# Rescheduling the staging and splitting of the FFN weights across the pipeline steps, and moving the bias transpose into the first step

A Trainium2 kernel in raw Bass, reviewed for correctness before it was run.

## The reference

~~~python
import numpy as np
import jax
import jax.numpy as jnp
def _softmax(x, axis=-1):
    return jax.nn.softmax(x, axis=axis)
def _gelu(x):
    return jax.nn.gelu(x, approximate=True)
def _silu(x):
    return jax.nn.silu(x)
def _sigmoid(x):
    return jax.nn.sigmoid(x)
def _layernorm(x, axis=-1, eps=1e-05):
    m = jnp.mean(x, axis=axis, keepdims=True)
    v = jnp.var(x, axis=axis, keepdims=True)
    return (x - m) / jnp.sqrt(v + eps)
def _scatter_add(tgt, idx, src, axis=0):
    return tgt.at[idx].add(src)
def _segment_sum(src, seg, n):
    return jax.ops.segment_sum(src, seg, n)
kernel_name = 'mk_adj_ffn_d1_adj_r2_e3c1ee'
def setup_inputs(seed: int=0):
    np.random.seed(seed)
    _w = jnp.asarray
    def _rec_inputs():
        import jax
        import jax.numpy as jnp
        _gk = jax.random.key(seed)
        x = -0.0002928 + 1 * jax.random.normal(jax.random.fold_in(_gk, 1), (16, 512, 128), jnp.float32)
        _w = (1.0 + jnp.arange(512, dtype=jnp.float32)) ** (-0.5)
        _w = _w / _w.mean()
        _pij = jnp.clip(0.00390625 * _w[:, None] * _w[None, :], 0.0, 1.0)
        _a = jax.random.uniform(jax.random.fold_in(_gk, 2), (16, 512, 512)) < _pij
        _af = _a.astype(jnp.float32)
        _af = _af * jax.random.uniform(jax.random.fold_in(_gk, 3), (16, 512, 512), jnp.float32, 0.05, 0.999995)
        adj = _af
        return (x, adj)
    x, adj = _rec_inputs()
    def _L0_gnn_setup():
        import jax, jax.numpy as jnp
        import numpy as np
        B, N, D = (4, 2048, 128)
        DENSITY = 0.02
        key = jax.random.key(seed)
        kx, ka1, ka2, kwt, kbt, kwh, kth = jax.random.split(key, 7)
        x = jax.random.normal(kx, (B, N, D), dtype=jnp.float32)
        mask = jax.random.uniform(ka1, (B, N, N)) < DENSITY
        vals = jax.random.uniform(ka2, (B, N, N), dtype=jnp.float32)
        adj = jnp.where(mask, vals, 0.0).astype(jnp.float32)
        s = 0.02
        W_t = s * jax.random.normal(kwt, (D, D), dtype=jnp.float32)
        b_t = s * jax.random.normal(kbt, (D,), dtype=jnp.float32)
        W_h = s * jax.random.normal(kwh, (D, D), dtype=jnp.float32)
        theta = s * jax.random.normal(kth, (D, D), dtype=jnp.float32)
        return {'x': x, 'adj': adj, 'W_t': W_t, 'b_t': b_t, 'W_h': W_h, 'theta': theta}
    _L0_gnn_all = _L0_gnn_setup()
    _L0_gnn_in = {k: v for k, v in _L0_gnn_all.items() if k in ('W_t', 'b_t', 'W_h', 'theta')}
    del _L0_gnn_all
    def _L0_ffn_setup():
        import jax, jax.numpy as jnp
        import numpy as np
        B, S, D, F, E, K = (8, 1024, 128, 512, 8, 2)
        key = jax.random.key(seed)
        ks = jax.random.split(key, 10)
        s = 0.02
        return {'x': jax.random.normal(ks[0], (B, S, D), dtype=jnp.float32), 'Wr': jax.random.normal(ks[1], (D, E), dtype=jnp.float32) * s, 'W1s': jax.random.normal(ks[2], (D, F), dtype=jnp.float32) * s, 'b1s': jnp.zeros((F,), dtype=jnp.float32), 'W2s': jax.random.normal(ks[3], (F, D), dtype=jnp.float32) * s, 'b2s': jnp.zeros((D,), dtype=jnp.float32), 'W1p': jax.random.normal(ks[4], (E, D, F), dtype=jnp.float32) * s, 'b1p': jnp.zeros((E, F), dtype=jnp.float32), 'W2p': jax.random.normal(ks[5], (E, F, D), dtype=jnp.float32) * s, 'b2p': jnp.zeros((E, D), dtype=jnp.float32)}
    _L0_ffn_all = _L0_ffn_setup()
    _L0_ffn_in = {k: v for k, v in _L0_ffn_all.items() if k in ('Wr', 'W1s', 'b1s', 'W2s', 'b2s', 'W1p', 'b1p', 'W2p', 'b2p')}
    del _L0_ffn_all
    return {'x': x, 'adj': adj, 'L0_gnn_W_t': _L0_gnn_in['W_t'], 'L0_gnn_b_t': _L0_gnn_in['b_t'], 'L0_gnn_W_h': _L0_gnn_in['W_h'], 'L0_gnn_theta': _L0_gnn_in['theta'], 'L0_ffn_Wr': _L0_ffn_in['Wr'], 'L0_ffn_W1s': _L0_ffn_in['W1s'], 'L0_ffn_b1s': _L0_ffn_in['b1s'], 'L0_ffn_W2s': _L0_ffn_in['W2s'], 'L0_ffn_b2s': _L0_ffn_in['b2s'], 'L0_ffn_W1p': _L0_ffn_in['W1p'], 'L0_ffn_b1p': _L0_ffn_in['b1p'], 'L0_ffn_W2p': _L0_ffn_in['W2p'], 'L0_ffn_b2p': _L0_ffn_in['b2p']}
def reference(x, adj, L0_gnn_W_t, L0_gnn_b_t, L0_gnn_W_h, L0_gnn_theta, L0_ffn_Wr, L0_ffn_W1s, L0_ffn_b1s, L0_ffn_W2s, L0_ffn_b2s, L0_ffn_W1p, L0_ffn_b1p, L0_ffn_W2p, L0_ffn_b2p):
    import jax
    import jax.numpy as jnp
    def _L0_gnn_ref(x, adj, W_t, b_t, W_h, theta):
        import jax, jax.numpy as jnp
        import numpy as np
        B, N, D = (4, 2048, 128)
        DENSITY = 0.02
        in_degrees = jnp.sum(adj, axis=-1)
        norm = jnp.power(in_degrees + 1e-06, -0.5)[..., None]
        f_hom = jnp.einsum('bnd,de->bne', x, theta) * norm
        f_hom = jnp.einsum('bnm,bmd->bnd', adj, f_hom) * norm
        f_het = jnp.einsum('bnd,de->bne', x, W_h)
        gate = jax.nn.sigmoid(jnp.einsum('bnd,de->bne', x, W_t) + b_t)
        out = gate * f_hom + (1.0 - gate) * f_het
        return jax.nn.elu(out)
    def _L0_ffn_ref(x, Wr, W1s, b1s, W2s, b2s, W1p, b1p, W2p, b2p):
        import jax, jax.numpy as jnp
        import numpy as np
        B, S, D, F, E, K = (8, 1024, 128, 512, 8, 2)
        gelu = lambda t: jax.nn.gelu(t, approximate=False)
        shared = gelu(x @ W1s + b1s) @ W2s + b2s
        rw = jax.nn.softmax(x @ Wr, axis=-1)
        topw, topi = jax.lax.top_k(rw, K)
        topw = topw / jnp.sum(topw, axis=-1, keepdims=True)
        mask = jnp.sum(jax.nn.one_hot(topi, E, dtype=topw.dtype) * topw[..., None], axis=-2)
        h = gelu(jnp.einsum('bsd,edf->bsef', x, W1p) + b1p)
        priv = jnp.einsum('bsef,efd->bsed', h, W2p) + b2p
        routed = jnp.einsum('bsed,bse->bsd', priv, mask)
        return shared + routed
    x = x + _L0_gnn_ref(_layernorm(x, axis=-1), adj, L0_gnn_W_t, L0_gnn_b_t, L0_gnn_W_h, L0_gnn_theta)
    x = x + _L0_ffn_ref(_layernorm(x, axis=-1), L0_ffn_Wr, L0_ffn_W1s, L0_ffn_b1s, L0_ffn_W2s, L0_ffn_b2s, L0_ffn_W1p, L0_ffn_b1p, L0_ffn_W2p, L0_ffn_b2p)
    return x
_drawn_inputs = setup_inputs
def setup_inputs(seed=0):
    import zlib
    import numpy as np
    out = dict(_drawn_inputs(seed))
    spreads = {'L0_ffn_b1s': (0.0, 0.8),
     'L0_ffn_b2s': (0.0, 0.8),
     'L0_ffn_b1p': (0.0, 0.8),
     'L0_ffn_b2p': (0.0, 2.0)}
    factors = {'L0_gnn_b_t': 5.716,
     'L0_gnn_W_h': 8.0,
     'L0_ffn_Wr': 8.0,
     'L0_ffn_W1s': 8.0,
     'L0_ffn_W2s': 8.0,
     'L0_ffn_W1p': 8.0,
     'L0_ffn_W2p': 8.0}
    for name, (base, spread) in spreads.items():
        noise = np.random.default_rng([zlib.crc32(name.encode()), seed]).standard_normal(out[name].shape)
        drawn = base * np.exp(spread * noise) if base else spread * noise
        out[name] = jnp.asarray(drawn.astype(out[name].dtype))
    for name, factor in factors.items():
        out[name] = (out[name] * factor).astype(out[name].dtype)
    return out
~~~

## The kernel before

This version passed the check below.

Parts that the change does not touch are left out, as marked.

~~~python
from contextlib import ExitStack
import concourse.bass as bass
from concourse import mybir
ALU = mybir.AluOpType
ACT = mybir.ActivationFunctionType
AX = mybir.AxisListType
F32 = mybir.dt.float32
F16 = mybir.dt.float16
I32 = mybir.dt.int32
P = 128
WS = 64.0
BLK = 256
GROUP_BATCHES = (10, 6)
GROUPS = len(GROUP_BATCHES)
RING = 11
AHEAD = 6
EARLY = 6
ACC = 4
BIG = 1.0e30
LN_EPS, DEG_EPS = 1e-5, 1e-6
HET = 5
MIX_HOM, MIX_OUT, MIX_ELU, MIX_X2, MIX_STATS, MIX = 4, 5, 6, 7, 8, 9
R_MASK, R_GAP, R_RANK_READ, R_IDX, ROUTE = 12, 13, 16, 19, 22
def build(nc, x, adj, W_t, b_t, W_h, theta, Wr, W1s, b1s, W2s, b2s, W1p, b1p, W2p, b2p, out):
    NB, S, D = x.shape
    T = S // P
    F = W1s.shape[1]
    FC = F // P
    E = Wr.shape[1]
    assert D == P and S == 512 and F == 512 and E == 8 and NB == sum(GROUP_BATCHES) and NB % 2 == EARLY % 2 == 0
    FIRST = [sum(GROUP_BATCHES[:g]) for g in range(GROUPS + 1)]
    REG = NB * S + BLK
    NBLKS = [(2 * n * S - E) // BLK + E for n in GROUP_BATCHES]
    NBLKS = [n + n % 2 for n in NBLKS]
    BLK0 = [sum(NBLKS[:g]) for g in range(GROUPS + 1)]
    NK, MOST = sum(NBLKS), max(NBLKS)
    BG = max(GROUP_BATCHES)
    PADROW = E * REG
    MAXB = BG * S // BLK
    rows = nc.dram_tensor("expert_rows", (PADROW + BLK, 2 * D), F16, kind="Internal").ap()
    ys = [nc.dram_tensor(f"expert_out{g}", (NBLKS[g] * BLK, D), F32, kind="Internal").ap() for g in range(GROUPS)]
    xc_dram = nc.dram_tensor("xn2_t", (NB * P, 2 * S), F16, kind="Internal").ap()
    with ExitStack() as ctx:
        def sb(name, shape, dt=F32):
            return ctx.enter_context(nc.sbuf_tensor(name, shape, dt))
        def sem(name):
            return ctx.enter_context(nc.semaphore(name))
        def sem2(name):
            return [sem(name + "_even"), sem(name + "_odd")]
        ps = ctx.enter_context(nc.psum_tensor("ps", [P, 8, 512], F32))
        ident = sb("ident", [P, P])
        ident16 = sb("ident16", [P, P], F16)
        before = sb("before", [P, P], F16)
# ... lines 54 to 69 left out
        w2 = sb("w2", [P, E + 1, FC, 2, D], F16)
        b1_rows = sb("b1_rows", [P, P])
        b1 = sb("b1", [P, (E + 1) * FC])
        b2 = sb("b2", [P, E, D])
# ... lines 74 to 91 left out
        xc = sb("xc", [P, 2, 2, S], F16)
        r_top = sb("r_top", [P, 2, T])
        r_ne = sb("r_ne", [P, T, E])
        r_cand = sb("r_cand", [P, T, E])
        r_idx = sb("r_idx", [P, T])
        r_l2 = sb("r_l2", [P, T, E])
        r_mask = sb("r_mask", [P, 2, T, E], F16)
        r_red = sb("r_red", [P, E])
        prefix = sb("prefix", [P, 2, E], F16)
        r_gap = sb("r_gap", [P, T])
        r_exp = sb("r_exp", [P, T])
        r_sum = sb("r_sum", [P, T])
        r_pos = sb("r_pos", [P, T, E])
        r_prod = sb("r_prod", [P, 2 * T, E])
        kp = sb("kp", [P, 2, 80])
        idx = sb("idx", [P, 2, 2 * T], I32)
        keep = sb("keep", [P, NB, 80])
        x2_all = sb("x2_all", [P, NB, T * D])
        t_sum = sb("t_sum", [P, GROUPS, E])
        t_own = sb("t_own", [P, GROUPS, E], F16)
        t_cnt = sb("t_cnt", [P, GROUPS, E])
        t_first = sb("t_first", [P, GROUPS + 1, E])
        t_cmp = sb("t_cmp", [P, E, MAXB])
        t_nblk = sb("t_nblk", [P, E])
        t_low = sb("t_low", [P, E, E])
        t_start = sb("t_start", [P, E])
        t_end = sb("t_end", [P, E])
        t_delta = sb("t_delta", [P, GROUPS, E])
        t_past_all = sb("t_past", [P, MOST, E])
        t_eraw_all = sb("t_eraw", [P, MOST])
        t_used_all = sb("t_used", [P, MOST])
        t_off_all = sb("t_off", [P, MOST])
        t_row_all = sb("t_row", [P, MOST])
        tab_e = sb("tab_e", [P, NK], I32)
        tab_four = sb("tab_four", [P, NK], I32)
        t_ef = sb("t_ef", [P, NK + 4])
        t_pair = sb("t_pair", [P, NK + 2])
        tab_row = sb("tab_row", [P, NK], I32)
        tab_pad = sb("tab_pad", [P, E], I32)
        y_prod_all = sb("y_prod", [P, BG * 2 * T, E])
        y_off_all = sb("y_off", [P, BG * 2 * T])
        y_idx = sb("y_idx", [P, GROUPS, BG * 2 * T], I32)
        h_sb = adj_sb
        h_hi = sb("h_hi", [P, 2, FC, 512], F16)
        h_lo = sb("h_lo", [P, 2, FC, 512], F16)
        deg_junk = h_hi[:, 0]
        rows_sb = sb("rows_sb", [P, 2, 2, 2 * D], F16)
        xb = sb("xb", [P, 2, 2, BLK], F16)
        y_sb = sb("y_sb", [P, 2, 2, D])
        y_half = sb("y_half", [P, 2, 2, D])
        xcb = sb("xcb", [P, 2, 2, S], F16)
        yg = work[:, 0:RING * 2 * T * D].rearrange("p (r j d) -> p r j d", r=RING, d=D)
        wb = sb("wb", [P, 2, 2 * T])
        acc = sb("acc", [P, ACC, T * D])
        const_in, bias_in, w_in = sem("const_in"), sem("bias_in"), sem2("w_in")
        const_made, w_high, w_low, setup_v = sem("const_made"), sem("w_high"), sem("w_low"), sem("setup_v")
        b1_turned, b1_out, pad_zeroed, empty_zeroed = sem("b1_turned"), sem("b1_out"), sem("pad_zeroed"), sem("empty_zeroed")
        x_in, adj_in, res_in = sem2("x_in"), sem2("adj_in"), sem2("res_in")
        x2_read, bt_cut = sem("x2_read"), sem("bt_cut")
        x2_saved, xc_saved, keep_saved, scattered = sem2("x2_saved"), sem2("xc_saved"), sem2("keep_saved"), sem2("scattered")
        stats1, eps1, rsq1, xn_done, deg_done = sem("stats1"), sem("eps1"), sem("rsq1"), sem("xn_done"), sem("deg_done")
        adj_turned, adj_out, xn_turned, xn_out = sem("adj_turned"), sem("adj_out"), sem("xn_turned"), sem("xn_out")
        proj_done, th_done, het_done, hom_done, mix, elu_min, elu_exp = (
            sem("proj_done"), sem("th_done"), sem("het_done"), sem("hom_done"), sem("mix"), sem("elu_min"), sem("elu_exp"))
        eps2, rsq2, xn2_done, high_done, low_done = sem("eps2"), sem("rsq2"), sem("xn2_done"), sem("high_done"), sem("low_done")
        xc_turned, xc_out, logits_done, gap_exp, rank_done, route, rows_go = (
            sem("xc_turned"), sem("xc_out"), sem("logits_done"), sem("gap_exp"), sem("rank_done"), sem("route"), sem("rows_go"))
        counted, count_done, pad_rows, tables, indices = sem("counted"), sem("count_done"), sem("pad_rows"), sem("tables"), sem("indices")
        rows_in, y_saved, rows_turned, xb_out = sem2("rows_in"), sem2("y_saved"), sem("rows_turned"), sem("xb_out")
        up_done, h_done, split_hi, split_done, down_done, y_part, y_done = (
            sem("up_done"), sem("h_done"), sem("split_hi"), sem("split_done"), sem("down_done"), sem("y_part"), sem("y_done"))
        xcb_in, out_saved, gathered = sem2("xcb_in"), [sem(f"out_saved{r}") for r in range(ACC)], [sem(f"gathered{r}") for r in range(RING)]
        sh_up, sh_h, sh_split, sh_down, sh_comb, sh_add, wb_done = (
            sem("sh_up"), sem("sh_h"), sem("sh_split"), sem("sh_down"), sem("sh_comb"), sem("sh_add"), sem("wb_done"))
        TABLES = 11
        def back(half, par, n):
            q = (par - n) % 2
            h = half + (par - n - q) // 2
            return 2 * h + q, h, q
        def known(b):
            return isinstance(b, int)
        def parts(b):
            return [not (known(b) and not 0 <= b - n < NB) for n in range(5)]
        def steps(eng, body):
            for half in (0, 1):
                body(half)
            with eng.Fori(2, NB // 2 - 1) as half:
                body(half)
            for half in range(NB // 2 - 1, NB // 2 + 2):
                body(half)
        def adds(i):
            half = GROUP_BATCHES[0] // 2
            if i < half:
                return range(2 * i, 2 * i + 2)
            return range(i + half, i + half + 1 if i < NB - EARLY - 1 else NB)
        def cut_in(step):
            first = 2 * (step - (NB - 1))
            return [n for n in (first, first + 1) if 0 <= n <= E and known(step)]
        def cut_order(n):
            return (n - 1) % (E + 1)
        block = ctx.enter_context(nc.Block())
        @block.sync
        def _(sp):
            def x_load(b, turn, p):
                if not (known(b) and b < 2):
                    sp.wait_ge(xn_done, b - 1)
                sp.dma_start(xin[:, p], x[bass.ds(b, 1)].rearrange("a (t p) d -> p (a t) d", p=P)).then_inc(x_in[p], 16)
            def adj_load(b, turn, p):
                if not (known(b) and b < 2):
                    sp.wait_ge(adj_turned, T * (b - 1))
                    sp.wait_ge(deg_done, b - 1)
                sp.dma_start(adj_sb[:, p], adj[bass.ds(b, 1)].rearrange("a (t p) m -> p (a t) m", p=P)).then_inc(adj_in[p], 16)
            def residual_load(b, turn, p):
                if not (known(b) and b < 2):
                    sp.wait_ge(xn2_done, b - 1)
                    sp.sem_inc(x2_read, 1)
                    sp.wait_ge(x2_saved[p], 16 * turn)
                sp.dma_start(x2[:, p], x[bass.ds(b, 1)].rearrange("a (t p) d -> p (a t) d", p=P)).then_inc(res_in[p], 16)
            def x2_save(b, turn, p):
                sp.wait_ge(mix, MIX * b + MIX_X2)
                sp.dma_start(x2_all[:, bass.ds(b, 1), :], x2[:, p].rearrange("p t d -> p (t d)")).then_inc(x2_saved[p], 16)
            def xc_save(b, turn, p):
                sp.wait_ge(xc_out, b + 1)
                sp.dma_start(xc_dram[bass.ds(b * P, P), :], xc[:, p].rearrange("p h s -> p (h s)")).then_inc(xc_saved[p], 16)
            def keep_save(b, turn, p):
                sp.wait_ge(route, ROUTE * (b + 1))
                sp.dma_start(keep[:, bass.ds(b, 1), :], kp[:, p]).then_inc(keep_saved[p], 16)
            def body(half):
                for par in range(2):
                    b = back(half, par, 0)[0]
                    s0, s1, s2, s3, s4 = parts(b)
                    ahead = parts(back(half, par, -1)[0])[0]
                    if ahead:
                        x_load(*back(half, par, -1))
                    if s1:
                        residual_load(*back(half, par, 1))
                    if s4:
                        keep_save(*back(half, par, 4))
                    if ahead:
                        adj_load(*back(half, par, -1))
                    if s3:
                        xc_save(*back(half, par, 3))
                    if s2:
                        x2_save(*back(half, par, 2))
                    if known(b):
                        for n in cut_in(b + 1):
                            weights_load(n)
                        if b >= NB:
                            xc_in(b - NB)
            def xc_in(b):
                sp.wait_ge(xc_saved[b % 2], 16 * (b // 2 + 1))
                if b >= 2:
                    sp.wait_ge(sh_up, FC * (b - 1))
                sp.dma_start(xcb[:, b % 2].rearrange("p h s -> p (h s)"), xc_dram[b * P:(b + 1) * P, :]).then_inc(xcb_in[b % 2], 16)
            def weights_load(n):
                e, q = cut_order(n), n % 2
                if n >= 2:
                    sp.wait_ge(w_low, n - 1)
                u, d = (W1p[e], W2p[e]) if e < E else (W1s, W2s)
                sp.dma_start(w_stage[:, q, 0, :], u).then_inc(w_in[q], 16)
                sp.dma_start(w_stage[:, q, 1, :].rearrange("p (c d) -> p c d", c=FC), d.rearrange("(c p) d -> p c d", p=P)).then_inc(w_in[q], 16)
            x_load(0, 0, 0)
            adj_load(0, 0, 0)
            for src, dst in ((W_t, w_gnn[:, 0:D]), (W_h, w_gnn[:, D:2 * D]), (theta, w_gnn[:, 2 * D:3 * D]), (Wr, wr_f[:])):
                sp.dma_start(dst, src).then_inc(const_in, 16)
            sp.dma_start(bt_row[:], b_t.rearrange("(a d) -> a d", a=1)).then_inc(const_in, 16)
            steps(sp, body)
            sp.wait_ge(pad_rows, 1)
            for e in range(E):
                row = sp.value_load(tab_pad[0:1, e:e + 1], min_val=0, max_val=PADROW - BLK)
                sp.dma_start(rows[bass.ds(row, BLK), :].rearrange("(s p) c -> p s c", p=P), zeros16[:]).then_inc(pad_zeroed, 16)
            sp.wait_ge(tables, TABLES * GROUPS + 2)
            sp.wait_ge(pad_zeroed, 16 * E)
            sp.wait_ge(empty_zeroed, 16)
            for q in range(2):
                sp.wait_ge(scattered[q], 16 * 2 * T * NB // 2)
            def block_in(k, q, first):
                row = sp.value_load(tab_row[0:1, bass.ds(k, 1)], min_val=0, max_val=PADROW)
                if not first:
                    sp.wait_ge(rows_turned, k - 1)
                sp.dma_start(rows_sb[:, q], rows[bass.ds(row, BLK), :].rearrange("(s p) c -> p s c", p=P)).then_inc(rows_in[q], 16)
            def block_out(g, n, q):
                sp.wait_ge(y_done, BLK0[g] + n + 1)
                sp.dma_start(ys[g][bass.ds(n * BLK, BLK), :].rearrange("(s p) d -> p s d", p=P), y_sb[:, q]).then_inc(y_saved[q], 16)
            for k in range(AHEAD):
                block_in(k, k % 2, k < 2)
                if k == 1:
                    for b in range(4, EARLY + 2):
                        xc_in(b)
            for g in range(GROUPS):
                tail = AHEAD if g == GROUPS - 1 else 0
                with sp.Fori(0, (NBLKS[g] - tail) // 2) as half:
                    for q in range(2):
# ... lines 285 to 303 left out
        def _(pool):
            pool.memset(zeros16[:], 0.0).then_inc(const_made, 1)
            pool.memset(b1_rows[:], 0.0).then_inc(const_made, 1)
            pool.wait_ge(const_made, 2)
            pool.dma_start(b1_rows[0:E * FC, :], b1p.rearrange("e (c p) -> (e c) p", p=P)).then_inc(bias_in, 16)
            pool.dma_start(b1_rows[E * FC:(E + 1) * FC, :], b1s.rearrange("(c p) -> c p", p=P)).then_inc(bias_in, 16)
            pool.dma_start(b2[:], b2p.rearrange("(a e) d -> a e d", a=1).to_broadcast([P, E, D])).then_inc(bias_in, 16)
            pool.dma_start(b2s_bc[:], b2s.rearrange("(a d) -> a d", a=1).to_broadcast([P, D])).then_inc(bias_in, 16)
            pool.dma_start(rows[PADROW:PADROW + BLK, :].rearrange("(s p) c -> p s c", p=P), zeros16[:]).then_inc(empty_zeroed, 16)
            pool.memset(ident[:], 0.0).then_inc(const_made, 1)
            pool.memset(before[:], 1.0).then_inc(const_made, 1)
            pool.memset(ones16[:], 1.0).then_inc(const_made, 1)
# ... lines 316 to 319 left out
            pool.wait_ge(const_made, 9)
            pool.affine_select(out=ident[:], in_=ident[:], compare_op=ALU.not_equal, fill=1.0, base=0,
                               pattern=[[-1, P]], channel_multiplier=1).then_inc(const_made, 1)
            pool.affine_select(out=before[:], in_=before[:], compare_op=ALU.is_gt, fill=0.0, base=0,
                               pattern=[[1, P]], channel_multiplier=-1).then_inc(const_made, 1)
            pool.wait_ge(const_made, 11)
            pool.tensor_copy(ident16[:], ident[:]).then_inc(const_made, 1)
            pool.iota(blk_iota[:], [[1, MOST]], base=0, channel_multiplier=0, allow_small_or_imprecise_dtypes=True).then_inc(const_made, 1)
            pool.iota(cap_iota[:], [[BLK, MAXB]], base=0, channel_multiplier=0, allow_small_or_imprecise_dtypes=True).then_inc(const_made, 1)
# ... lines 329 to 381 left out
        def _(act):
# ... lines 383 to 434 left out
            def xc_to_sbuf(half, par):
# ... lines 436 to 439 left out
                act.activation(xc[:, p].rearrange("p h s -> p (h s)"), ps[:, 6].bitcast(F16), ACT.Copy).then_inc(xc_out, 1)
            def shared_gelu(b, q, first):
                for c in range(FC):
                    act.wait_ge(sh_up, FC * b + c + 1)
                    if c == 0 and not first:
                        act.wait_ge(sh_split, b - 1)
                        act.wait_ge(sh_down, b - 1)
# ... lines 447 to 454 left out
            def body(half):
                for par in range(2):
# ... lines 457 to 486 left out
                    if known(b) and b == 0:
                        act.wait_ge(b1_turned, 1)
                        act.activation(b1[:], ps[:, 6, 0:(E + 1) * FC], ACT.Copy).then_inc(b1_out, 1)
                    if known(b) and b == NB + 3:
# ... lines 491 to 495 left out
            act.wait_ge(sh_split, EARLY)
            def gelu(k, q, first):
                e = act.value_load(tab_e[0:1, bass.ds(k, 1)], min_val=0, max_val=E - 1)
                if not first:
                    act.wait_ge(split_done, k - 1)
                for c in range(FC):
# ... lines 502 to 505 left out
                    if c % 2:
                        last.then_inc(h_done, 1)
            def xb_to_sbuf(k, q, first):
                act.wait_ge(rows_turned, k + 1)
                if not first:
                    act.wait_ge(up_done, 2 * (k - 1))
                act.activation(xb[:, q].rearrange("p h s -> p (h s)"), ps[:, 6 + q].bitcast(F16)[:, 0:2 * BLK], ACT.Copy).then_inc(xb_out, 1)
# ... lines 513 to 528 left out
        def _(dve):
# ... lines 530 to 762 left out
            def cut_router_weights():
                dve.wait_ge(const_in, 16 * 5)
                dve.wait_ge(bias_in, 16 * 4)
                dve.tensor_scalar(wr16[:, 0], wr_f[:], WS, None, ALU.mult).then_inc(setup_v, 1)
                dve.tensor_tensor(b2[:], b2[:], b2s_bc[:].unsqueeze(1).to_broadcast([P, E, D]), ALU.add).then_inc(setup_v, 1)
# ... lines 768 to 821 left out
            def add_up(b):
# ... lines 823 to 830 left out
                for k in range(2):
                    if k == 1:
                        dve.wait_ge(sh_add, 2 * T * b + T)
                    for t in range(T):
                        a = total[:, t * D:(t + 1) * D]
                        dve.scalar_tensor_tensor(out=a, in0=yg[:, r, k * T + t], scalar=wb[:, q, k * T + t:k * T + t + 1],
                                                 in1=a if k else x2_all[:, b, t * D:(t + 1) * D],
                                                 op0=ALU.mult, op1=ALU.add).then_inc(sh_add, 1)
            for q in range(2):
# ... lines 840 to 871 left out
            dve.wait_ge(sh_down, EARLY)
            def split(k, q, first):
                dve.wait_ge(h_done, 2 * (k + 1))
                if not first:
                    dve.wait_ge(down_done, k - 1)
                dve.tensor_copy(h_hi[:, q, :, 0:BLK], h_sb[:, q, :, 0:BLK]).then_inc(split_hi, 1)
                dve.wait_ge(split_hi, k + 1)
                dve.tensor_tensor(h_lo[:, q, :, 0:BLK], h_sb[:, q, :, 0:BLK], h_hi[:, q, :, 0:BLK], ALU.subtract).then_inc(split_done, 1)
            def y_to_sbuf(k, turn, q, first):
                e = dve.value_load(tab_e[0:1, bass.ds(k, 1)], min_val=0, max_val=E - 1)
                dve.wait_ge(down_done, k + 1)
                if not first:
                    dve.wait_ge(y_saved[q], 16 * turn)
                o = ps[:, 4 + q].rearrange("p (s h d) -> p s h d", s=2, h=2)
# ... lines 886 to 911 left out
        def _(pe):
            def turn_adj(half, par, n, j):
# ... lines 914 to 918 left out
                for t in range(T):
                    last = pe.transpose(ps[:, j % 2, t * P:(t + 1) * P], adj_sb[:, p, t, j * P:(j + 1) * P], ident[:])
                last.then_inc(adj_turned, 1)
            def turn_xn(half, par):
                b, turn, p = back(half, par, 1)
                pe.wait_ge(xn_done, b + 1)
                if not (known(b) and b == 0):
                    pe.wait_ge(xn_out, b)
                for t in range(T):
                    last = pe.transpose(ps[:, 2, t * P:(t + 1) * P], xn[:, t], ident[:])
                last.then_inc(xn_turned, 1)
            def turn_xc(half, par):
                b, turn, p = back(half, par, 3)
                pe.wait_ge(low_done, b + 1)
                if known(b) and b == 0:
                    pe.wait_ge(b1_out, 1)
                else:
                    pe.wait_ge(xc_out, b)
                for h in range(2):
                    for t in range(T):
                        last = pe.transpose(ps[:, 6].bitcast(F16)[:, h * S + t * P:h * S + (t + 1) * P], xr[:, p, t, h], ident16[:])
                last.then_inc(xc_turned, 1)
            def project(half, par, tiles):
                b, turn, p = back(half, par, 1)
                pe.wait_ge(xn_out, b + 1)
                for t in tiles:
                    if not (known(b) and b == 0 and t < 2):
                        tb, tt = (b, t - 2) if t >= 2 else (b - 1, t + 2)
                        pe.wait_ge(het_done, HET * tb + tt + 1)
                    lhs = xn_t[:, t * P:(t + 1) * P]
                    pe.matmul(ps[:, 3 + t % 2, 0:3 * D], lhs, w_gnn[:], start=True, stop=False)
                    pe.matmul(ps[:, 3 + t % 2, 0:D], ones16[0:1, :], bt16[:, 0], start=False, stop=False)
                    pe.matmul(ps[:, 3 + t % 2, 0:D], ones16[0:1, :], bt16[:, 1], start=False, stop=True).then_inc(proj_done, 1)
            def logits(half, par):
                b, turn, p = back(half, par, 3)
                pe.wait_ge(xc_out, b + 1)
                if known(b) and b == 0:
                    pe.wait_ge(setup_v, 3)
                else:
                    pe.wait_ge(route, ROUTE * (b - 1) + R_RANK_READ)
                for t in range(T):
                    o = ps[:, 7, t * E:(t + 1) * E]
                    hi, lo = (xc[:, p, h, t * P:(t + 1) * P] for h in range(2))
                    pe.matmul(o, hi, wr16[:, 0], start=True, stop=False)
                    pe.matmul(o, hi, wr16[:, 1], start=False, stop=False)
                    last = pe.matmul(o, lo, wr16[:, 0], start=False, stop=True)
                last.then_inc(logits_done, 1)
            def homophily(half, par):
                b, turn, p = back(half, par, 2)
                pe.wait_ge(adj_out, T * (b + 1))
                pe.wait_ge(th_done, T * (b + 1))
                if not (known(b) and b == 0):
                    pe.wait_ge(mix, MIX * (b - 1) + MIX_HOM)
                for t in range(T):
                    for j in range(T):
                        last = pe.matmul(ps[:, 5, t * D:(t + 1) * D], adj_t[:, j, t * P:(t + 1) * P], f_sb[:, j],
                                         start=(j == 0), stop=(j == T - 1))
                last.then_inc(hom_done, 1)
            def rank(half, par):
                b, turn, p = back(half, par, 3)
                pe.wait_ge(route, ROUTE * b + R_MASK)
                def o(t):
                    return ps[:, 7, 64 + t * E:64 + T * E]
                pe.matmul(o(0), before[:], r_mask[:, p].rearrange("p t e -> p (t e)"), start=True, stop=False)
                for t in range(T - 1):
                    for u in range(t + 1, T):
                        pe.matmul(ps[:, 7, 64 + u * E:64 + (u + 1) * E], ones16[:], r_mask[:, p, t], start=False, stop=False)
                for u in range(T):
                    last = pe.matmul(ps[:, 7, 64 + u * E:64 + (u + 1) * E], ones16[:], prefix[:, p], start=False, stop=(u == T - 1))
                last.then_inc(rank_done, 1)
            def body(half):
                for par in range(2):
                    b = back(half, par, 0)[0]
                    s0, s1, s2, s3, s4 = parts(b)
                    if s2:
                        homophily(half, par)
                    if s1:
                        turn_xn(half, par)
                    if s3:
                        turn_xc(half, par)
                    if s1:
                        turn_adj(half, par, 1, 2)
                        turn_adj(half, par, 1, 3)
                    if s3:
                        logits(half, par)
                    if s1:
                        project(half, par, (0, 1))
                    if s0:
                        turn_adj(half, par, 0, 0)
                    if s1:
                        project(half, par, (2, 3))
                    if s0:
                        turn_adj(half, par, 0, 1)
                    if s3:
                        rank(half, par)
                    if known(b) and b == NB + 1:
                        pe.wait_ge(w_low, 1)
                        shared_up(0, 0, 0, True)
                    if known(b) and b == NB + 2:
                        shared_up(1, 1, 0, False)
            def shared_up(b, q, turn, first):
                pe.wait_ge(xcb_in[q], 16 * (turn + 1))
                for c in range(FC):
                    if not first:
                        pe.wait_ge(sh_h, FC * (b - 1) + c + 1)
                    hi, lo = (w1[:, E, h, c * P:(c + 1) * P] for h in range(2))
                    pe.matmul(ps[:, c], hi, xcb[:, q, 0], start=True, stop=False)
                    pe.matmul(ps[:, c], hi, xcb[:, q, 1], start=False, stop=False)
                    pe.matmul(ps[:, c], lo, xcb[:, q, 0], start=False, stop=True).then_inc(sh_up, 1)
            def shared_down(b, q, first):
                pe.wait_ge(sh_split, b + 1)
                if not first:
                    pe.wait_ge(sh_comb, b - 1)
                for t in range(T):
                    o = ps[:, 4 + q, t * D:(t + 1) * D]
                    for c in range(FC):
                        hh, hl = h_hi[:, q, c, t * P:(t + 1) * P], h_lo[:, q, c, t * P:(t + 1) * P]
                        pe.matmul(o, hh, w2[:, E, c, 0], start=(c == 0), stop=False)
                        pe.matmul(o, hh, w2[:, E, c, 1], start=False, stop=False)
                        last = pe.matmul(o, hl, w2[:, E, c, 0], start=False, stop=(c == FC - 1))
                last.then_inc(sh_down, 1)
            pe.wait_ge(const_made, 12)
            pe.wait_ge(const_in, 16 * 5)
            pe.wait_ge(bt_cut, 2)
            pe.wait_ge(bias_in, 16 * 4)
            pe.transpose(ps[:, 6, 0:P], b1_rows[:], ident[:]).then_inc(b1_turned, 1)
            steps(pe, body)
            pe.wait_ge(counted, 3)
            last = pe.matmul(ps[:, 7, 128:128 + GROUPS * E], ones16[:], t_own[:].rearrange("p g e -> p (g e)"), start=True, stop=True)
            last.then_inc(count_done, 1)
            for b in range(EARLY):
                shared_down(b, b % 2, b < 2)
                if b + 2 < EARLY:
                    shared_up(b + 2, b % 2, b // 2 + 1, False)
            pe.wait_ge(tables, TABLES * GROUPS + 2)
            pe.wait_ge(w_low, E + 1)
            pe.wait_ge(sh_h, FC * EARLY)
            pe.wait_ge(sh_comb, EARLY)
            def expert(k):
                return pe.value_load(tab_e[0:1, bass.ds(k, 1)], min_val=0, max_val=E - 1)
            def turn_rows(k, turn, q, first):
                pe.wait_ge(rows_in[q], 16 * (turn + 1))
                if not first:
                    pe.wait_ge(xb_out, k - 1)
                for h in range(2):
                    for t in range(BLK // P):
                        last = pe.transpose(ps[:, 6 + q].bitcast(F16)[:, h * BLK + t * P:h * BLK + (t + 1) * P],
                                            rows_sb[:, q, t, h * D:(h + 1) * D], ident16[:])
                last.then_inc(rows_turned, 1)
            def up(e, k, q, first):
                pe.wait_ge(xb_out, k + 1)
                if not first:
                    pe.wait_ge(h_done, 2 * (k - 1))
                for c in range(FC):
                    o = ps[:, 2 * q + c // 2, (c % 2) * BLK:(c % 2 + 1) * BLK]
                    hi, lo = (w1[:, bass.ds(e, 1), h, c * P:(c + 1) * P].rearrange("p a f -> p (a f)") for h in range(2))
                    pe.matmul(o, hi, xb[:, q, 0], start=True, stop=False)
                    pe.matmul(o, hi, xb[:, q, 1], start=False, stop=False)
                    last = pe.matmul(o, lo, xb[:, q, 0], start=False, stop=True)
                    if c % 2:
                        last.then_inc(up_done, 1)
            def down(e, k, q, first):
                pe.wait_ge(split_done, k + 1)
                if not first:
                    pe.wait_ge(y_done, k - 1)
                o = ps[:, 4 + q].rearrange("p (s h d) -> p s h d", s=2, h=2)
                for c in range(FC):
                    w = w2[:, bass.ds(e, 1), c].rearrange("p a h d -> p (a h d)")
                    for s in range(BLK // P):
                        pe.matmul(ps[:, 4 + q, 2 * s * D:2 * (s + 1) * D], h_hi[:, q, c, s * P:(s + 1) * P], w,
                                  start=(c == 0 and s == 0), stop=False)
                    for s in range(BLK // P):
                        last = pe.matmul(o[:, s, 0], h_lo[:, q, c, s * P:(s + 1) * P], w[:, 0:D],
                                         start=False, stop=(c == FC - 1 and s == BLK // P - 1))
                last.then_inc(down_done, 1)
            turn_rows(0, 0, 0, True)
            turn_rows(1, 0, 1, True)
            for k in range(2):
                up(expert(k), k, k, True)
                turn_rows(k + 2, 1, k, False)
            for k in range(2):
                up(expert(k + 2), k + 2, k, False)
                turn_rows(k + 4, 2, k, False)
                down(expert(k), k, k, True)
            with pe.Fori(1, NK // 2 - 2) as half:
                four = pe.value_load(tab_four[0:1, bass.ds(2 * half, 1)], min_val=0, max_val=E ** 4 - 1)
                for q in range(2):
                    k = 2 * half + q
                    up(four // E ** (q + 2) % E, k + 2, q, False)
                    turn_rows(k + 4, half + 2, q, False)
                    down(four // E ** q % E, k, q, False)
            for k in range(NK - 4, NK):
                if k + 2 < NK:
                    up(expert(k + 2), k + 2, k % 2, False)
                down(expert(k), k, k % 2, False)
            pe.wait_ge(h_done, 2 * NK)
            pe.wait_ge(y_done, NK)
            shared_up(EARLY, 0, EARLY // 2, True)
            with pe.Fori(EARLY // 2, NB // 2 - 1) as half:
                shared_up(2 * half + 1, 1, half, False)
                shared_down(2 * half, 0, False)
                shared_up(2 * half + 2, 0, half + 1, False)
                shared_down(2 * half + 1, 1, False)
            shared_up(NB - 1, 1, NB // 2 - 1, False)
            shared_down(NB - 2, 0, False)
            shared_down(NB - 1, 1, False)
_INS = ['x', 'adj', 'L0_gnn_W_t', 'L0_gnn_b_t', 'L0_gnn_W_h', 'L0_gnn_theta', 'L0_ffn_Wr', 'L0_ffn_W1s', 'L0_ffn_b1s',
        'L0_ffn_W2s', 'L0_ffn_b2s', 'L0_ffn_W1p', 'L0_ffn_b1p', 'L0_ffn_W2p', 'L0_ffn_b2p']
_OUTS = [((16, 512, 128), 'float32')]
def kernel(**inputs):
    import numpy as _np
    import concourse.bacc as _bacc
    from concourse import mybir as _mybir
    from concourse.bass_utils import run_bass_kernel_spmd as _run
    nc = _bacc.Bacc("TRN2", target_bir_lowering=False, num_devices=1)
    arrays, args = {}, []
    for name in _INS:
        a = _np.ascontiguousarray(inputs[name])
        arrays[f"in_{name}_dram"] = a
        args.append(nc.dram_tensor(f"in_{name}_dram", a.shape, _mybir.dt.from_np(a.dtype), kind="ExternalInput").ap())
    for i, (shape, dtype) in enumerate(_OUTS):
        dt = _mybir.dt.from_np(_np.dtype(dtype))
        args.append(nc.dram_tensor(f"out_{i}_dram", shape, dt, kind="ExternalOutput").ap())
    build(nc, *args)
    r = _run(nc, [arrays], core_ids=[0])
    got = tuple(r.results[0][f"out_{i}_dram"] for i in range(len(_OUTS)))
    return got[0]
~~~

## The change

The nine weight sets (eight experts and the shared FFN) used to be loaded and cut into fp16 high and low parts during the last steps of the batch pipeline. The change spreads that work out with an explicit table, `CUTS`. Five sets are handled in steps 0 to 2, while the pipeline is still filling and the engines have spare time, and the other four in steps NB-1 to NB+1. The transpose of `b1_rows` also moves from before the pipeline to the end of TensorE's step 0, so that the first adjacency transposes need not wait for the bias loads.

~~~diff
--- before.py
+++ after.py
@@ -183,11 +183,11 @@
             half = GROUP_BATCHES[0] // 2
             if i < half:
                 return range(2 * i, 2 * i + 2)
             return range(i + half, i + half + 1 if i < NB - EARLY - 1 else NB)
+        CUTS = {0: (0, 1), 1: (2, 3), 2: (4,), NB - 1: (5,), NB: (6,), NB + 1: (7, 8)}
         def cut_in(step):
-            first = 2 * (step - (NB - 1))
-            return [n for n in (first, first + 1) if 0 <= n <= E and known(step)]
+            return CUTS.get(step, ()) if known(step) else ()
         def cut_order(n):
             return (n - 1) % (E + 1)
         block = ctx.enter_context(nc.Block())
         @block.sync
@@ -1010,8 +1010,11 @@
                     if s0:
                         turn_adj(half, par, 0, 1)
                     if s3:
                         rank(half, par)
+                    if known(b) and b == 0:
+                        pe.wait_ge(bias_in, 16 * 4)
+                        pe.transpose(ps[:, 6, 0:P], b1_rows[:], ident[:]).then_inc(b1_turned, 1)
                     if known(b) and b == NB + 1:
                         pe.wait_ge(w_low, 1)
                         shared_up(0, 0, 0, True)
                     if known(b) and b == NB + 2:
@@ -1039,10 +1042,8 @@
                 last.then_inc(sh_down, 1)
             pe.wait_ge(const_made, 12)
             pe.wait_ge(const_in, 16 * 5)
             pe.wait_ge(bt_cut, 2)
-            pe.wait_ge(bias_in, 16 * 4)
-            pe.transpose(ps[:, 6, 0:P], b1_rows[:], ident[:]).then_inc(b1_turned, 1)
             steps(pe, body)
             pe.wait_ge(counted, 3)
             last = pe.matmul(ps[:, 7, 128:128 + GROUPS * E], ones16[:], t_own[:].rearrange("p g e -> p (g e)"), start=True, stop=True)
             last.then_inc(count_done, 1)
~~~

## The check

The check is the build for the chip, then a run in the instruction-level simulator with its race detector on. The run must end, and the outputs must be finite and agree with the reference within bounds. The ways it can end:

A. it passes
B. a data race: two accesses to the same memory (SBUF, PSUM or DRAM) that nothing orders, a PSUM bank conflict among them
C. a semaphore race: a wait that different increments can meet, or an increment or clear that is not ordered with a wait and can change what the wait sees
D. deadlock or hang: instructions wait on each other for ever, whether the build finds the cycle, the simulator stops, or the run times out
E. NaN or inf turns up in an output or on the way
F. wrong values: finite, but they differ from the reference by more than the check allows
G. a read of memory that was never written or still holds another tile's data, or an access out of bounds
H. the build refuses the kernel: no space, an operand or instruction that the hardware rules do not allow, or a check of the builder such as low-precision accumulation
I. the chip stops the program with an error

## The review, before the run

**Which steps exist.** `back(half, par, 0)` gives b = 2*half + par. `steps` runs halves 0 and 1 as integers (b = 0..3), halves 2..6 in `Fori` (b symbolic), and halves 7..9 as integers (b = 14..19). `known` therefore admits 0..3 and 14..19, and every key of `CUTS` (0, 1, 2, 15, 16, 17) is a known step. The table names 0..8 once each and in order, so a total of E + 1 = 9 for `w_low` is right on paper.

**Who loads the sets.** This is the place that deserves the least trust. Sync is the only visible issuer: `weights_load` is local to it, and its one call is `for n in cut_in(b + 1): weights_load(n)` inside `body`. The load runs one step ahead of the cut.
- Old table: b = 14 called `cut_in(15)` and loaded sets 0 and 1. Every later set followed in the same way.
- New table: b = 0 calls `cut_in(1)` = (2, 3), b = 1 calls `cut_in(2)` = (4,), b = 14 gives (5,), b = 15 gives (6,), and b = 16 gives (7, 8).
- `cut_in(0)` = (0, 1) would need b = -1, which no half produces.

The code before `steps(sp, body)` loads x, adj, the GNN weights, `Wr` and `bt_row`. It never calls `weights_load`, and the diff adds no prologue. Sets 0 and 1 are never loaded.

**What follows, with numbers.** At b = 0 Sync issues `x_load(1)` and `adj_load(1)`, then enters `weights_load(2)`. That meets `sp.wait_ge(w_low, n - 1)`, which is w_low >= 1. The first increment of `w_low` is the cut of set 0, which must wait for its two DMAs on `w_in[0]` (32). The cutting code is not shown, but the old version passed with the race detector on, so it must wait on `w_in` before reading `w_stage`. `w_in[0]` stands at 0, and the only other DMAs that raise it are for sets 2, 4, 6 and 8, which sit behind Sync's blocked wait.

Sync waits for the cut and the cut waits for Sync. Sync also carries every later x, adj and residual load, so the whole pipeline starves. The Trainium skill's page "Debugging Trainium Hangs" lists an unsatisfiable set of semaphore waits as one of the causes of a kernel hang.

**Bias transpose, checked.** TensorE at step 0 does `turn_adj` for j = 0 and 1 in banks 0 and 1, then waits for `bias_in` 64 and writes bank 6. The Pool queue issues the bias DMAs early. ScalarE at b == 0 waits `b1_turned` and raises `b1_out`. The next user of bank 6 is `turn_xc`, first run at step 3, and for batch 0 it waits `b1_out, 1`. Ordered, and no cycle is visible.

**Staging reuse, checked.** Had sets 0 and 1 been loaded, set n would wait for w_low >= n - 1. That is the cut of set n - 2 in the same half of `w_stage`, and each such cut falls in the same step as the load or earlier. Safe.

**Consumers, checked.** `shared_up(0...)` at NB + 1 waits w_low >= 1, and set 0 maps through `cut_order` to the shared FFN. The experts wait `w_low, E + 1`. Both are right if the cuts run.

**Other ways to fail.** Nothing reads `w_stage` without `w_in`, so a read of unwritten memory should not come before the stall. No shape, dtype or numeric step changes. Some race in the hidden cutting code, now overlapping the early steps, is possible but would have to be reported before the stop.

Chances: A 2%, B 1%, C 1%, D 93%, E 0.5%, F 0.5%, G 1%, H 0.5%, I 0.5%.

Forecast: D

## The result

The version deadlocked.

~~~text
DeadlockException: Deadlock detected!
simulate(): machine quiescent with 49 timeline(s) still parked — deadlock:
  core 0 I-1546: parked on SemWait { wait: SyncWait { sync_type: semaphore, id: 102, ant_name: Some("w_in_even"), wait_mode: sem_ge_imm, wait_value: Some(32), wait_reg: None }, receive_overhead_ns: 8 }
  core 0 I-1547: parked on DeviceAcquire { device: Engine { engine: Activation, component: WAIT_STAGE }, role: OTHER, parts: DeviceParts { mask: 65535, mode: 0 } }
  core 0 I-1549: parked on DeviceAcquire { device: Engine { engine: Activation, component: WAIT_STAGE }, role: OTHER, parts: DeviceParts { mask: 65535, mode: 0 } }
  core 0 I-1550: parked on DeviceAcquire { device: Engine { engine: Activation, component: WAIT_STAGE }, role: OTHER, parts: DeviceParts { mask: 65535, mode: 0 } }
  core 0 I-1552: parked on DeviceAcquire { device: Engine { engine: Activation, component: WAIT_STAGE }, role: OTHER, parts: DeviceParts { mask: 65535, mode: 0 } }
  core 0 I-1554: parked on DeviceAcquire { device: Engine { engine: Activation, component: WAIT_STAGE }, role: OTHER, parts: DeviceParts { mask: 65535, mode: 0 } }
  core 0 I-2476: parked on SemWait { wait: SyncWait { sync_type: semaphore, id: 105, ant_name: Some("w_high"), wait_mode: sem_ge_imm, wait_value: Some(1), wait_reg: None }, receive_overhead_ns: 7 }
  core 0 I-2477: parked on DeviceAcquire { device: Engine { engine: DVE, component: WAIT_STAGE }, role: OTHER, parts: DeviceParts { mask: 65535, mode: 0 } }
  core 0 I-2479: parked on DeviceAcquire { device: Engine { engine: DVE, component: WAIT_STAGE }, role: OTHER, parts: DeviceParts { mask: 65535, mode: 0 } }
  core 0 I-2480: parked on DeviceAcquire { device: Engine { engine: DVE, component: WAIT_STAGE }, role: OTHER, parts: DeviceParts { mask: 65535, mode: 0 } }
  core 0 I-2482: parked on DeviceAcquire { device: Engine { engine: DVE, component: WAIT_STAGE }, role: OTHER, parts: DeviceParts { mask: 65535, mode: 0 } }
  core 0 I-4076: parked on DeviceAcquire { device: Engine { engine: PE, component: WAIT_STAGE }, role: OTHER, parts: DeviceParts { mask: 65535, mode: 0 } }
  core 0 I-4076: parked on SemWait { wait: SyncWait { sync_type: semaphore, id: 131, ant_name: Some("xn_done"), wait_mode: sem_ge_imm, wait_value: Some(1), wait_reg: None }, receive_overhead_ns: 29 }
  core 0 I-4077: parked on DeviceAcquire { device: Engine { engine: PE, component: WAIT_STAGE }, role: OTHER, parts: DeviceParts { mask: 65535, mode: 0 } }
[cut]
~~~

## The repair

A later version passed the same check. Against the failing version:

~~~diff
--- before.py
+++ after.py
@@ -249,18 +249,20 @@
                     sp.wait_ge(w_low, n - 1)
                 u, d = (W1p[e], W2p[e]) if e < E else (W1s, W2s)
                 sp.dma_start(w_stage[:, q, 0, :], u).then_inc(w_in[q], 16)
                 sp.dma_start(w_stage[:, q, 1, :].rearrange("p (c d) -> p c d", c=FC), d.rearrange("(c p) d -> p c d", p=P)).then_inc(w_in[q], 16)
             x_load(0, 0, 0)
             adj_load(0, 0, 0)
             for src, dst in ((W_t, w_gnn[:, 0:D]), (W_h, w_gnn[:, D:2 * D]), (theta, w_gnn[:, 2 * D:3 * D]), (Wr, wr_f[:])):
                 sp.dma_start(dst, src).then_inc(const_in, 16)
             sp.dma_start(bt_row[:], b_t.rearrange("(a d) -> a d", a=1)).then_inc(const_in, 16)
+            for n in cut_in(0):
+                weights_load(n)
             steps(sp, body)
             sp.wait_ge(pad_rows, 1)
             for e in range(E):
                 row = sp.value_load(tab_pad[0:1, e:e + 1], min_val=0, max_val=PADROW - BLK)
                 sp.dma_start(rows[bass.ds(row, BLK), :].rearrange("(s p) c -> p s c", p=P), zeros16[:]).then_inc(pad_zeroed, 16)
             sp.wait_ge(tables, TABLES * GROUPS + 2)
             sp.wait_ge(pad_zeroed, 16 * E)
             sp.wait_ge(empty_zeroed, 16)
             for q in range(2):
~~~

## Why

**The fault.** `CUTS` puts sets 0 and 1 in step 0, while Sync loads a set one step before it is cut: `for n in cut_in(b + 1):` then `weights_load(n)`. The smallest b that `back(half, par, 0)` produces is 0, so Sync's smallest lookup is `cut_in(1)` = (2, 3). `cut_in(0)` is never asked for on Sync. No code ahead of `steps(sp, body)` in the failing version loads sets 0 and 1 either. In the version before, the first cut step was NB - 1 = 15 and b = 14 loaded for it, so the one-step lead needed no prologue.

**Code order.** On Sync at b = 0, `x_load` and `adj_load` for batch 1 come first, and then `weights_load(2)`. Inside it, `sp.wait_ge(w_low, n - 1)` stands ahead of both `dma_start` lines. With n = 2 it needs w_low >= 1. The DMAs after it are the first in Sync's order that would raise `w_in[0]`.

On ScalarE the waiter is I-1546, parked on `w_in_even` with `wait_value: Some(32)`. That is two DMAs of 16, one full set. On VectorE the waiter is I-2476, parked on `w_high` at 1. Neither entry prints its engine; the entries that follow each name Activation and DVE.

**Who waits for whom.** ScalarE waits for a set on `w_in[0]`, and the first DMAs that would raise it, those of set 2, stand behind Sync's wait on `w_low`. VectorE waits for `w_high`. The lines that raise `w_high` and `w_low` are left out above. The names and the two parked waits fit ScalarE making the high part and raising `w_high`, and VectorE then making the low part and raising `w_low`. On that reading the circle is Sync, VectorE, ScalarE, Sync, with all three semaphores at 0.

TensorE's wait on `xn_done` at 1 is most likely a consequence; the line that raises `xn_done` is left out above. The line is `pe.wait_ge(xn_done, b + 1)` in `turn_xn`, first called in step 1 for batch 0. TensorE's code order puts the moved b1 transpose at the end of step 0, ahead of this wait. So the moved transpose is not what stopped the run.

**The repair.** It adds two lines ahead of `steps(sp, body)`: `for n in cut_in(0):` and `weights_load(n)`. Sets 0 and 1 skip the `w_low` wait, because `if n >= 2:` guards it. Their four DMAs raise `w_in[0]` and `w_in[1]` to 32 each. The step 0 cuts can then run and raise `w_low`.

After that each load has its release. Sets 2 and 3 at b = 0 need w_low at 1 and 2, which the step 0 cuts give. Set 4 at b = 1 needs 3, from set 2's cut in step 1. Sets 5 to 8 at b = 14, 15, 16 and 16 need 4, 5, 6 and 7, each from a cut no later than the step of the load.

This cures the fault: the missing data is now loaded, and no wait was removed or loosened. The two lines are the whole repair, and none is unrelated. The table and the moved transpose stay, and the repaired version passed, so neither was at fault in itself.

**Not settled.** The printed tool text is cut and shows no Sync entry. Sync's place is read from the code. The exact order of the cuts within ScalarE's and VectorE's step 0 is not shown.

## On a chip

The fault would hang a chip too, since the waits depend on DMAs that are never issued. The Trainium skill's page "Debugging Trainium Hangs" names unsatisfiable semaphore waits as a cause of hangs and describes an execute that outlives its timeout ending in `NRT_TIMEOUT` or status 1204. No chip run is shown.

## The review in hindsight

The review named the fault and the letter. The deciding step was to list the values of b that `steps` produces and ask which one would call the first lookup: "`cut_in(0)` = (0, 1) would need b = -1, which no half produces." It then looked for a prologue ahead of `steps(sp, body)` and found none. Its count of 32 on `w_in[0]` is the value in the tool's message.

One sentence is true but does not explain where the run stopped. The review says "Sync also carries every later x, adj and residual load, so the whole pipeline starves." The run stopped sooner than that. TensorE is parked on `xn_done` at 1, which is batch 0, and `x_load(0, 0, 0)` and `adj_load(0, 0, 0)` stand ahead of `steps`. Batch 0's data had been asked for, so the missing later loads do not explain that wait. The parked ScalarE and VectorE are the likelier holders. The forecast does not depend on this.

## What to carry to other kernels

When a schedule table serves both a consumer at step s and a loader that looks up s + 1, moving work into the first step leaves the loader with no step of the loop in which to fetch it. List the step values each engine really reaches, and check that every entry of the table is both loaded and used. If the loader's first lookup is past the first entry, that entry has to be loaded some other way, for example ahead of the loop, or moved to a later step.
